# A change to a kernel

A Trainium2 kernel in raw Bass. Each change is traced through the code before it is run; then its result is given, and at the end why.

## The inputs

From the reference program:

~~~python
kernel_name = 'mk_adaln_attn_ffn_d1_seqx_r4_269f49'
~~~

The reference program's inputs, by name, type and shape:

~~~text
x: float32 [32, 64, 1024]
itok_B_0_15: int32 [32]
itok_B_1_7: int32 [32]
L0_cond_weights: float32 [16, 64, 64]
L0_attn_Wq: float32 [4096, 1024]
L0_attn_Wk: float32 [1024, 1024]
L0_attn_Wv: float32 [1024, 1024]
L0_attn_Wo: float32 [1024, 4096]
L0_attn_q_norm_w: float32 [128]
L0_attn_k_norm_w: float32 [128]
L0_cond2_weight: float32 [1024, 1024]
L0_cond2_bias: float32 [1024]
L0_cond2_lora_a_weights: float32 [8, 16, 1024]
L0_cond2_lora_b_weights: float32 [8, 1024, 16]
L0_cond2_scaling_factors: float32 [8]
L0_ffn_W_base: float32 [1024, 1024]
L0_ffn_b_base: float32 [1024]
L0_ffn_enc0: float32 [32, 1024]
L0_ffn_enc1: float32 [8, 1024]
L0_ffn_coefs0: float32 [3, 1024, 32]
L0_ffn_coefs1: float32 [3, 1024, 8]
L0_ffn_mask0: bool [3, 1024, 32]
L0_ffn_mask1: bool [3, 1024, 8]
~~~

## The kernel

This version passes the check below. Parts that the changes do not touch are left out, as marked.

~~~python
from collections import Counter
from contextlib import ExitStack
import math
import numpy as np
import concourse.bass as bass
from concourse import mybir
F32 = mybir.dt.float32
F32R = mybir.dt.float32r
I32 = mybir.dt.int32
U8 = mybir.dt.uint8
ALU = mybir.AluOpType
ACT = mybir.ActivationFunctionType
# ... lines 13 to 16 left out
HEADS, KV_HEADS, HD = 32, 8, 128
GROUP = HEADS // KV_HEADS
TOKENS = BATCH * SEQ
BLOCK = 512
TILES = BLOCK // P
BLOCKS = TOKENS // BLOCK
BPT = P // SEQ
WIDE = 512
UNIT_CHUNKS = 4
# ... lines 26 to 29 left out
MAINS = 4
# ... lines 31 to 36 left out
AT = dict(square=0.15, mean=1.3, scale=1.7,
          tq=2.8, tq_hi=3.4, tq_lo=3.9,
          s=4.8, s_add=5.5, s_exp=6.3, s_norm=6.4,
          tp=7.9, tp_hi=8, tp_lo=8.6,
# ... lines 41 to 47 stand in the diff
QUADS = {"11": 0, "21": 1, "12": 2, "22": 3}
LEFT = {"11": 0, "s3": 1, "12": 2, "s2": 1, "s1": 0, "22": 3, "s4": 2}
# ... lines 50 to 75 stand in the diff
        self.quarter, self.side = 0, {}
# ... lines 77 to 82 stand in the diff
    def add(self, stage, *key):
        self.count[stage] += 1
        self.number[stage, key] = self.count[stage]
        self.stages.append((stage, key))
    def fill(self, bank, stage, key, emptied_by):
        self.emptied[stage, key] = self.bank[bank]
        self.bank[bank] = emptied_by, key
# ... lines 90 to 95 stand in the diff
        self.main_before[stage, key] = self.main_left[bank]
        self.main_left[bank] = emptied_by
        return bank
# ... lines 99 to 105 left out
    def later(self, delay, work):
        self.at(self.quarter, delay, work)
    def at(self, base, delay, work):
        self.side.setdefault(base + delay, []).append(work)
    def tick(self):
        self.quarter += 1
        while self.side and min(self.side) <= self.quarter:
            for work in self.side.pop(min(self.side)):
                work()
class Order(Plan):
# ... lines 116 to 130 stand in the diff
        self.chunk, self.prepared_at = 0, self.preparations()
        self.first_tiles = [None, None]
        self.setup()
        self.blocks()
        self.stages_of = {}
        for stage, key in self.stages:
            self.stages_of.setdefault(stage, []).append(key)
    def setup(self):
# ... lines 139 to 143 left out
        for stage in ("coef_masked", "coef_two", "coef_three", "coef_scaled", "coef_hi", "coef_lo"):
# ... lines 145 to 152 left out
        for c in range(UNIT_CHUNKS):
            if c % 2 == 0:
                self.main("basis_mm", (c // 2,), ("even", ()) if c == 0 else ("wt", (1,)))
# ... lines 156 to 219 left out
        for stage in ("adidf", "admask", "gain_both", "gains"):
# ... lines 221 to 249 left out
    def product(self, n, u):
        self.main("weff_mm", (n, u), ("f_copy", (n, u)) if n < KT else ("beff_lo", (u,)))
        for c in range(UNIT_CHUNKS):
# ... lines 253 to 264 left out
    def gather(self, blk):
        for j in range(TILES * BPT):
            self.add("mixw_load", blk, j)
    def split_mix(self, blk, t):
        if t == tiles_of(blk)[0]:
# ... lines 270 to 272 left out
        self.x_before[blk, t] = self.x_left[t % 2]
        self.add("x_hi", blk, t)
        self.add("x_lo", blk, t)
    def mix(self, blk, t):
        for i, bank in enumerate(("qt", "s")):
            self.fill(bank, "mix_mm", (blk, t, i), "a_lo")
            self.bank[bank] = "a_lo", ("mix", blk, t, i)
            self.act("mix", blk, t, i)
        self.mixed = self.x_left[t % 2] = "mix_mm", (blk, t, 1)
    def act(self, of, blk, t, i):
        self.act_before[of, blk, t, i] = self.act_left[t]
        self.add("a_hi", of, blk, t, i)
        self.add("a_lo", of, blk, t, i)
    def preparations(self):
# ... lines 287 to 293 stand in the diff
        for n in range(len(self.chunks)):
            if n >= SLOTS:
                last = max(free[n - SLOTS] + AT["w_hi"], last + 1.8)
            out.append(last)
        return out
    def prepare(self, both=False):
        n = self.chunk
        self.chunk += 1
        u, c = self.chunks[n]
        kind, blk, number = self.units[u]
        if c == 0 and kind == "kv" and number == 0 and blk > 0:
# ... lines 305 to 309 left out
        else:
            self.later(AT["w_lo"] - AT["w_hi"], lambda: self.add("w_lo", n))
    def blocks(self):
        for n in range(SLOTS, len(self.chunks)):
            self.at(self.prepared_at[n], 0, self.prepare)
        for at, pair in ((0, 0), (28, 1)):
            self.right_factors(pair, at, 14)
        for pair in (2, 3):
            self.right_factors(pair, QUARTERS * (self.first_step["o", 0, pair - 2] + len(OPS)), 19)
        for u, unit in enumerate(self.units):
            if unit[0] == "o":
                self.left_factors(unit)
        for k, (u, i) in enumerate(self.steps):
            kind, blk, n = self.units[u]
            if k == 0:
                self.split_mix(0, 3)
            if k in (1, 2):
                self.mix(0, k + 1)
            if kind == "kv":
# ... lines 329 to 336 stand in the diff
            self.tick()
    def right_factors(self, pair, start, apart):
        def loads(c):
            for i in range(4):
                self.add(f"t_load{i}", pair, c)
        def stores(c):
            for i in range(4):
                self.add(f"t_store{i}", pair, c)
        for c in range(2):
            self.at(start + apart * c, 0.5, lambda c=c: loads(c))
            for i, stage in enumerate(("t1", "t2", "t3", "t4")):
                self.at(start + apart * c, 6 + 0.8 * i, lambda c=c, stage=stage: self.add(stage, pair, c))
# ... lines 349 to 373 stand in the diff
            self.add("mm", k, c)
            if c < QUARTERS - 1:
                self.tick()
    def kv_step(self, k):
# ... lines 378 to 381 left out
        def after_scale():
            self.add("gain", k)
            self.at(base, AT["tq"], transpose)
        def transpose():
            self.fill("qt", "key_t", (k,), "k_lo")
            self.at(base, AT["tq_hi"], lambda: self.add("k_hi", k))
            self.at(base, AT["tq_lo"], lambda: self.add("k_lo", k))
        self.norm(k, lambda: self.add("v_lo", k), after_scale)
    def norm(self, k, after_mean, after_scale):
        self.norm_no[k] = len(self.norms)
        self.norms.append(k)
# ... lines 393 to 399 left out
        self.later(AT["square"], lambda: self.add("square", k))
        self.later(AT["mean"], mean)
        self.later(AT["scale"], scale)
    def q_step(self, k, g, t):
# ... lines 404 to 407 left out
        def transpose():
            self.fill("qt", "query_t", (k,), "q_lo")
            self.at(base, AT["tq_hi"], q_hi)
            self.at(base, AT["tq_lo"], lambda: self.add("q_lo", k))
# ... lines 412 to 423 left out
        def transpose_p():
            self.fill("pt", "prob_t", (k,), "p_lo")
            self.at(base, AT["tp_hi"], lambda: self.add("p_hi", k))
            self.at(base, AT["tp_lo"], lambda: self.add("p_lo", k))
        def values():
            self.fill("pv", "pv", (k,), "heads")
            self.at(base, AT["v_hi"], heads)
        def heads():
            self.heads_before[k] = self.heads_left
            self.add("heads", k)
        def after_scale():
            for when, work in (("tq", transpose), ("s", scores), ("s_add", softmax), ("s_exp", lambda: self.add("exp", k)),
                               ("s_norm", normalise), ("tp", transpose_p), ("v", values)):
# ... lines 437 to 467 stand in the diff
            else:
                self.later(AT["out"], lambda tp=tp: self.add("c12", k, tp))
                if last_pair:
                    self.later(AT["out"] + AT["x1"], lambda tp=tp: self.transpose_x1(blk, lo[tp]))
        if last_pair and m == 3:
            self.later(2, lambda: self.add("fx_load0", blk))
        if last_pair and m == 4:
# ... lines 475 to 489 stand in the diff
            self.bank[bank] = "a_lo", ("x1", blk, t, i)
            self.act("x1", blk, t, i)
        self.add("biased_x", blk, t)
    def low_rank(self, blk, pair):
        self.fill("pt", "low_mm", (blk, pair), "low_masked")
        self.add("low_masked", blk, pair)
        self.queries_before["low", blk, pair] = self.queries_left
        self.add("low_hi", blk, pair)
        self.add("low_lo", blk, pair)
    def f_step(self, k, blk, u, t):
        self.wide(k, ("acc", (k, u)))
        self.tick()
        if u == 1:
            self.act_left[t] = self.queries_left = self.heads_left = "mm", (k, 3)
# ... lines 504 to 507 left out
        self.later(AT["add"], finish)
        if u == 1 and blk + 1 < BLOCKS:
            self.later(AT["reload"], lambda: self.add(f"x{t}", blk + 1))
            self.later(AT["mix_split"], lambda: self.split_mix(blk + 1, t))
            self.later(AT["mix"], lambda: self.mix(blk + 1, t))
DMA_STAGES = ("coefs", "masks", "mixidx", "const", "mixw_load", "first", "raw", "x", "out", "f_store",
              "t_load", "t_store", "fx_load", "fx_store")
# ... lines 515 to 518 left out
        self.eng, self.order, self.done, self.reached = eng, order, done, {}
    def wait_ge(self, stage, *key):
        n = self.order.number[stage, key] * (16 if is_dma(stage) else 1)
        if self.reached.get(stage, 0) < n:
            self.eng.wait_ge(self.done[stage], n)
            self.reached[stage] = n
def build_program(nc, d, out):
    order = Order()
    ctx = ExitStack()
    with ctx:
        end = [SBUF_START]
        def at(offset, name, shape, dt=F32):
            return nc.alloc_sbuf_tensor_at(name, shape, dt, offset=offset)
# ... lines 532 to 589 left out
        pt_bank = ctx.enter_context(nc.psum_tensor("pt_bank", [P, WIDE], F32))
# ... lines 591 to 593 left out
        t_scratch = nc.dram_tensor("t_scratch", [KV_HEADS // 2, 4, 2, P, CHUNK], F32).ap()
# ... lines 595 to 620 left out
        def wide(slot, kt):
            return half_chunk(setup, UNIT_CHUNKS * slot + kt // 2, kt % 2)
        weff_slot = 0, 1
        def setup_part(slot, c, part):
            return setup[:, UNIT_CHUNKS * slot + c, part, :]
        def ring_part(n, part):
# ... lines 627 to 638 stand in the diff
            if kind == "f":
                return f_scratch[number, c].rearrange("p j n -> p (j n)")
            return {"kv": d["wkv"], "q": d["wq"]}[kind][number][c]
# ... lines 642 to 648 stand in the diff
            return acc[:, 2 + i // 2, (i % 2) * WIDE:(i % 2 + 1) * WIDE]
        def stationary_raw(n):
            return acc[:, 2 + n, :] if n < 2 else raw[order.raw_of["w2", n]]
# ... lines 652 to 654 left out
            return ap.rearrange("p (h o) -> p h o", o=1).broadcast_to([P, heads, HD])
        def rows_of(b):
            return slice(b * SEQ, (b + 1) * SEQ)
# ... lines 658 to 670 stand in the diff
            return 2 if step(k)[0] == "kv" else GROUP
        def norm_tile(k):
            return qn[order.norm_no[k] % 2]
# ... lines 674 to 676 left out
        def transposed(k):
            return "key_t" if step(k)[0] == "kv" else "query_t"
        def kv_of(k):
            kind, blk, g, t = step(k)
            return order.first_step["kv", blk, g // 2] + order.steps[k][1]
        def last_heads(k):
            kind, blk, n, t = step(k)
            if n > 0:
                return order.first_step["q", blk, 2 * n - 1] + order.steps[k][1]
            if blk > 0:
                return order.first_step["q", blk - 1, KV_HEADS - 1] + tiles_of(blk - 1).index(t)
# ... lines 688 to 699 left out
        def _(eng):
# ... lines 701 to 707 left out
            for stage, key in order.stages:
# ... lines 709 to 713 left out
                elif stage == "mixw_load":
# ... lines 715 to 720 left out
                    which = eng.value_load(mixidx[0:1, blk * TILES * BPT + j:blk * TILES * BPT + j + 1], min_val=0, max_val=15)
                    eng.dma_start(mixw_raw[b * SEQ:(b + 1) * SEQ, t, b * SEQ:(b + 1) * SEQ],
                                  d["mix_w"][bass.ds(which, 1), :, :].rearrange("a c n -> (a c) n")).then_inc(done["mixw_load"], 16)
                elif stage.startswith("raw"):
# ... lines 725 to 735 left out
                    else:
                        u, c = order.chunks[what]
                        kind, blk, n = order.units[u]
# ... lines 739 to 746 stand in the diff
            w = Waits(eng, order, done)
            def products(bank, terms, start, stop, further=False):
                for n, (lh, ll, rh, rl) in enumerate(terms):
                    for m, (a, b) in enumerate(((lh, rh), (lh, rl), (ll, rh))):
# ... lines 751 to 753 left out
            def main(stage, *key):
                before = order.main_before[stage, key]
                if before is not None:
                    w.wait_ge(before[0], *before[1])
                return bank_of(stage, *key)
            def empty(stage, *key):
                if order.emptied[stage, key] is not None:
                    emptied, of = order.emptied[stage, key]
                    w.wait_ge(emptied, *of)
            def act_here(of, blk, t):
                w.wait_ge("a_hi", of, blk, t, 1)
                w.wait_ge("a_lo", of, blk, t, 1)
# ... lines 766 to 768 left out
            for stage, key in order.stages:
                if stage == "basis_mm":
                    c, = key
                    if c % 2 == 0:
                        bank = main("basis_mm", c // 2)
# ... lines 774 to 790 left out
                elif stage == "weff_mm":
# ... lines 792 to 800 left out
                    products(bank[:, :], terms, c == 0, c == UNIT_CHUNKS - 1).then_inc(done["weff_mm"], 1)
# ... lines 802 to 809 left out
                elif stage == "mix_mm":
# ... lines 811 to 821 left out
                    mm.then_inc(done["mix_mm"], 1)
                elif stage == "x1_t":
                    blk, t, i = key
                    empty("x1_t", blk, t, i)
                    last = KV_HEADS // 2 - 1
                    tp = tiles_of(blk).index(t) % 2
                    w.wait_ge("c21", o_step(blk, last, 5), tp)
                    w.wait_ge("v7_add", o_step(blk, last, 1), tp)
                    if t in tiles_of(blk)[0:2]:
                        w.wait_ge("c12", o_step(blk, last, 6), tp)
# ... lines 832 to 834 left out
                elif stage == "low_mm":
# ... lines 836 to 838 left out
                    act_here("x1", blk, 2 * pair + 1)
# ... lines 840 to 842 left out
                elif stage == "mm" and step(key[0])[0] == "o":
                    k, c = key
                    kind, blk, pair, m = step(k)
                    tp, c = divmod(c, 2)
                    use = OPS[m][2]
                    if c == 0:
# ... lines 849 to 856 stand in the diff
                        elif m == 4:
# ... lines 858 to 867 stand in the diff
                    weights_here(n)
                    terms = [(lefts[:, left_slot(k), 0, tp, 2 * c + j, :], lefts[:, left_slot(k), 1, tp, 2 * c + j, :],
                              *half_chunk(ring, n % SLOTS, j)) for j in range(2)]
                    products(bank[:, :], terms, c == 0 and m in (0, 1), c == 1, further=True).then_inc(done["mm"], 1)
                elif stage == "mm":
                    k, c = key
                    kind, blk, n, t = step(k)
                    chunk = chunk_of(k, c)
                    if c == 0:
                        bank = main("mm", k, 0)
                    act_here("x1" if kind == "f" else "mix", blk, t)
# ... lines 879 to 881 left out
                    if kind == "f" and c == QUARTERS - 1:
# ... lines 883 to 885 left out
                        terms.append((low_h[:, tile(t)], low_l[:, tile(t)], beff_hi[:, half_of(n)], beff_lo[:, half_of(n)]))
                    products(bank[:, :], terms, c == 0, c == QUARTERS - 1).then_inc(done["mm"], 1)
# ... lines 888 to 895 left out
                elif stage == "score":
                    k, = key
                    kind, blk, g, t = step(k)
# ... lines 899 to 919 left out
                elif stage == "pv":
                    k, = key
                    kind, blk, g, t = step(k)
# ... lines 923 to 932 left out
        def _(eng):
            w = Waits(eng, order, done)
            def copy(dst, src, stage):
                eng.activation(dst, src, ACT.Copy).then_inc(done[stage], 1)
# ... lines 937 to 940 left out
            for stage, key in order.stages:
# ... lines 942 to 968 left out
                elif stage == "stat_hi":
                    n, = key
                    if n < 2:
                        w.wait_ge(f"first{n}")
# ... lines 973 to 996 left out
                elif stage == "beff_hi":
                    u, = key
                    w.wait_ge("weff_mm", KT, u, 3)
                    copy(beff_hi[:, half_of(u)], bank_of("weff_mm", KT, u)[:, :], "beff_hi")
                elif stage == "bias_hi":
                    u, = key
                    w.wait_ge("bsum", u, 15)
                    copy(bias_parts[:, u, 0, :], qn[u][:, :], "bias_hi")
                elif stage == "loraa_hi":
                    copy(loraa_hi[:, :, :], raw_here(("lora_a",)).rearrange("p (k n) -> p k n", k=KT), "loraa_hi")
                elif stage == "mixw_hi":
                    blk, = key
                    w.wait_ge("mixw_load", blk, TILES * BPT - 1)
                    w.wait_ge("mixw_zero")
                    if order.mix_before[blk] is not None:
                        mixed, of = order.mix_before[blk]
                        w.wait_ge(mixed, *of)
                    copy(mixw_hi[:, :, :], mixw_raw[:, :, :], "mixw_hi")
                elif stage == "x_hi":
                    blk, t = key
                    w.wait_ge(f"x{t}", blk)
                    used, of = order.x_before[blk, t]
                    w.wait_ge(used, *of)
                    copy(x_halves(t)[0], acc[:, t, :], "x_hi")
                elif stage == "a_hi":
                    of, blk, t, i = key
                    w.wait_ge("mix_mm" if of == "mix" else "x1_t", blk, t, i)
                    left, by = order.act_before[of, blk, t, i]
                    w.wait_ge(left, *by)
                    copy(act_out(t, i)[0], act_banks[i][:, :].rearrange("p (k n) -> p k n", k=4), "a_hi")
                elif stage == "w_hi":
                    n, = key
                    src = raw_here(n)
                    if n < UNIT_CHUNKS:
                        w.wait_ge("weff_mm", KT, 0, n)
                    elif n < SLOTS:
                        w.wait_ge("weff_mm", KT, 1, n - UNIT_CHUNKS)
# ... lines 1034 to 1040 stand in the diff
                    copy(ring_part(n, 0), src, "w_hi")
                elif stage == "v_hi":
                    k, = key
# ... lines 1044 to 1048 left out
                    copy(v_hi[:, tile_of(k), :, :], norm_bank(k)[:, 2 * HD:4 * HD].rearrange("p (j n) -> p j n", j=2), "v_hi")
# ... lines 1050 to 1057 left out
                elif stage == "k_hi":
# ... lines 1059 to 1064 left out
                    copy(keys_out(k)[0], qt_bank[:, 0:2 * P].rearrange("p (j b n) -> p j b n", j=2, b=BPT), "k_hi")
                elif stage == "q_hi":
# ... lines 1067 to 1072 left out
                    copy(qt_hi[:, :, :, :].rearrange("p b h n -> p h b n"),
# ... lines 1074 to 1092 left out
                elif stage == "heads":
                    k, = key
                    kind, blk, g, t = step(k)
                    i = order.steps[k][1]
                    w.wait_ge("pv", k)
                    used, of = order.heads_before[k]
                    w.wait_ge(used, *of)
                    copy(quads[:, 2 * (g % 2) + i // 2, i % 2, :, :].rearrange("p h (b n) -> p b h n", b=BPT),
                         pv_bank[:, :, :].rearrange("p b (h n) -> p b h n", h=GROUP), "heads")
                elif stage == "op_hi":
                    k, = key
                    kind, blk, pair, m = step(k)
                    factor = OPS[m][0]
                    if factor[0] == "s":
                        w.wait_ge(factor, blk, pair)
                    else:
# ... lines 1109 to 1130 stand in the diff
                    w.wait_ge("mm", k, 2 * tp + 1)
                    if order.number["v7_add", key] > 2:
                        w.wait_ge("v7_add", *order.stages_of["v7_add"][order.number["v7_add", key] - 3])
# ... lines 1134 to 1148 stand in the diff
                    if c == 1:
                        w.wait_ge(f"t_store{i}", pair, 0)
                    elif pair == 1:
                        w.wait_ge(f"t_store{i}", 0, 1)
                    elif pair > 1:
                        w.wait_ge("mm", o_step(0, pair - 2, len(OPS) - 1), 3)
# ... lines 1155 to 1157 left out
                elif stage.startswith("t_store"):
                    pair, c = key
                    i = int(stage[-1])
                    name = next(t for t in SUM_AT if SUM_AT[t] == i)
# ... lines 1162 to 1167 left out
                elif stage == "low_hi":
                    blk, pair = key
                    w.wait_ge("low_masked", blk, pair)
                    left, of = order.queries_before["low", blk, pair]
                    w.wait_ge(left, *of)
                    copy(low_h[:, slice(2 * pair * P, (2 * pair + 2) * P)], prob[:, :], "low_hi")
        @block.vector
        def _(eng):
            w = Waits(eng, order, done)
            def low(dst, src, upper, stage, *key, of=None):
                w.wait_ge(of if of else stage[:-2] + "hi", *key)
                eng.tensor_tensor(dst, src, f32(upper), ALU.subtract).then_inc(done[stage], 1)
            def add(dst, a, b, stage):
                eng.tensor_tensor(dst, a, b, ALU.add).then_inc(done[stage], 1)
            for stage, key in order.stages:
# ... lines 1183 to 1273 left out
                elif stage == "a_lo":
                    of, blk, t, i = key
# ... lines 1276 to 1362 left out
                elif stage == "p_lo":
                    k, = key
                    w.wait_ge("p_hi", k)
                    for b in range(BPT):
                        rest = eng.tensor_tensor(pt_lo[rows_of(b), b, :], pt_bank[rows_of(b), 0:256], f32(pt_hi[rows_of(b), b, :]),
                                                 ALU.subtract)
                    rest.then_inc(done[stage], 1)
                elif stage == "s3":
                    blk, pair = key
                    for i in range(TILES):
                        w.wait_ge("heads", order.first_step["q", blk, 2 * pair] + i)
                    eng.tensor_tensor(quad("21"), quad("11"), quad("21"), ALU.subtract).then_inc(done[stage], 1)
                elif stage == "s2":
                    blk, pair = key
                    w.wait_ge("op_hi", o_step(blk, pair, 1))
                    w.wait_ge("op_lo", o_step(blk, pair, 1))
                    for i in (2, 3):
                        w.wait_ge("heads", order.first_step["q", blk, 2 * pair + 1] + i)
                    eng.tensor_tensor(quad("21"), quad("22"), quad("21"), ALU.subtract).then_inc(done[stage], 1)
                elif stage == "s1":
                    blk, pair = key
                    w.wait_ge("s2", blk, pair)
                    w.wait_ge("op_hi", o_step(blk, pair, 0))
                    w.wait_ge("op_lo", o_step(blk, pair, 0))
                    eng.tensor_tensor(quad("11"), quad("11"), quad("21"), ALU.add).then_inc(done[stage], 1)
                elif stage == "s4":
                    blk, pair = key
                    w.wait_ge("s2", blk, pair)
                    w.wait_ge("op_hi", o_step(blk, pair, 2))
                    w.wait_ge("op_lo", o_step(blk, pair, 2))
                    eng.tensor_tensor(quad("12"), quad("12"), quad("21"), ALU.subtract).then_inc(done[stage], 1)
                elif stage == "v7_add":
                    k, tp = key
                    kind, blk, pair, m = step(k)
                    t = tiles_of(blk)[2 + tp]
                    w.wait_ge("v7_out", k, tp)
                    if pair > 0:
                        w.wait_ge("c21", o_step(blk, pair - 1, 5), tp)
# ... lines 1401 to 1405 left out
                elif stage == "op_lo":
                    k, = key
                    low(lefts[:, left_slot(k), 1, :, :, :], quads[:, LEFT[OPS[step(k)[3]][0]], :, :, :], lefts[:, left_slot(k), 0, :, :, :],
                        stage, k)
                elif stage in SUM_AT:
# ... lines 1411 to 1427 left out
                elif stage in ("c11", "c22", "c21", "c12"):
                    k, tp = key
                    kind, blk, pair, m = step(k)
                    t = tiles_of(blk)[tp if stage[1] == "1" else 2 + tp]
                    cols = half_of(int(stage[2]) - 1)
                    w.wait_ge("mm", k, 2 * tp + 1)
# ... lines 1434 to 1441 stand in the diff
                    kind, blk, n, t = step(k)
                    w.wait_ge("mm", k, 3)
                    w.wait_ge("biased_x", blk, t)
                    add(acc[:, t, half_of(i)], norm_bank(k)[:, :], acc[:, t, half_of(i)], stage)
                elif stage == "low_masked":
                    blk, pair = key
                    w.wait_ge("low_mm", blk, pair)
                    before = [k for k, in order.stages_of["prob_t"] if k < order.first_step["f", blk, 0]]
                    w.wait_ge("prob_t", before[-1])
# ... lines 1451 to 1453 left out
                    first = blk * TILES * BPT + pair * n_batch
                    chosen = admask[:, first:first + n_batch].rearrange("p (b o) -> p b o", o=1).broadcast_to([P, n_batch, SEQ])
# ... lines 1456 to 1459 left out
                elif stage == "low_lo":
                    blk, pair = key
                    cols = slice(2 * pair * P, (2 * pair + 2) * P)
                    low(low_l[:, cols], prob[:, :], low_h[:, cols], stage, blk, pair)
        @block.gpsimd
        def _(eng):
            w = Waits(eng, order, done)
            for stage, key in order.stages:
# ... lines 1468 to 1477 left out
                elif stage in ("x0", "x1", "x2", "x3"):
# ... lines 1479 to 1482 left out
                    elif t < 2:
                        left, of = order.first_tiles[t]
                        w.wait_ge(left, *of)
                    else:
                        for left, of in order.stage_left:
                            w.wait_ge(left, *of)
                    eng.dma_start(acc[:, t, :], d["x"][blk * TILES + t]).then_inc(done[stage], 16)
# ... lines 1490 to 1497 left out
                elif stage in ("fx_load0", "fx_load1"):
# ... lines 1499 to 1502 left out
                    w.wait_ge("s4", blk, last)
                    w.wait_ge("op_lo", o_step(blk, last, 4 if i == 0 else 6))
# ... lines 1505 to 1510 left out
                elif stage.startswith("out"):
# ... lines 1512 to 1515 left out
                    eng.dma_start(out[blk * TILES + t], acc[:, t, :]).then_inc(done[stage], 16)
            for t in range(TILES):
                w.wait_ge(f"out{t}", BLOCKS - 1)
            for left, of in order.stage_left:
                w.wait_ge(left, *of)
# ... lines 1521 to 1527 left out
def _basis():
    n = DM
    at = np.arange(n // 2)
# ... lines 1531 to 1596 left out
~~~

## The check

Each version is built for the chip and then run in the instruction-level simulator with its race detector on. The run must end, and the outputs must be finite and agree with the reference within bounds. A version can fail by a data race, a semaphore race, a deadlock, NaN or inf, wrong values, a read of memory that it has not written, or a refusal by the build. The simulator fills memory that was never written with NaN and refuses most reads of bytes that still belong to an earlier tile.

## Change 1, to the kernel above

~~~diff
--- before.py
+++ after.py
@@ -41,7 +41,7 @@
           v=10, v_hi=10.7, v_lo=11.3,
           add=1.6,
           mix_split=7.4, mix=9.8, reload=5.1,
-          x1=1.0, low=4.0, out=0.6,
+          x1=2.2, low=4.0, out=0.6,
           w_hi=0.3, w_lo=0.9)
 OPS = (("11", "11", "a"), ("s3", "t3", "d"), ("12", "21", "a"), ("s2", "t2", "b"),
        ("s1", "t1", "e"), ("22", "t4", "b"), ("s4", "22", "e"))
@@ -50,26 +50,31 @@
 A_SLOTS = 3
 SUM_AT = {"t1": 1, "t2": 3, "t3": 0, "t4": 2}
 LEFT_AT = (dict(s3=-9, s2=-3, s1=2.6, s4=6.6, op=(-8, -6, -2, 4.4, 8.4, 12.4, 16.4)),
-           dict(s3=-4, s2=11.8, s1=12.8, s4=15, op=(-8, -2.8, 3.9, 12.6, 14.9, 16, 18)))
+           dict(s3=-9, s2=-1, s1=2.6, s4=6.6, op=(-7.6, -3.6, 0.4, 4.4, 8.4, 12.4, 16.4)))
 QUARTERS = 4
 PART_OF = [(n + 2) % TILES for n in range(KT + 1)]
 def units():
     out = []
     for blk in range(BLOCKS):
-        out.append(("kv", blk, 0))
-        for pair in range(KV_HEADS // 2):
-            out += [("q", blk, 2 * pair), ("q", blk, 2 * pair + 1)]
-            if pair + 1 < KV_HEADS // 2:
-                out.append(("kv", blk, pair + 1))
-            out.append(("o", blk, pair))
-        out += [("f", blk, 0), ("f", blk, 1)]
+        out += [("kv", blk, 0), ("q", blk, 0), ("q", blk, 1), ("kv", blk, 1), ("o", blk, 0),
+                ("q", blk, 2), ("q", blk, 3), ("kv", blk, 2), ("o", blk, 1),
+                ("q", blk, 4), ("q", blk, 5), ("kv", blk, 3), ("o", blk, 2),
+                ("q", blk, 6), ("q", blk, 7), ("p", blk, 2), ("o", blk, 3),
+                ("f", blk, 0), ("f", blk, 1)]
     return out
+def ops_of(unit):
+    kind, blk, pair = unit
+    if kind == "p":
+        return range(4, len(OPS))
+    return range(4 if pair == 2 else len(OPS))
 def tiles_of(blk):
     return (0, 1, 2, 3) if blk % 2 == 0 else (2, 3, 0, 1)
-def steps_of(kind):
-    return len(OPS) if kind == "o" else TILES
-def chunks_of(kind):
-    return 2 * len(OPS) if kind == "o" else UNIT_CHUNKS
+def is_o(unit):
+    return unit[0] in ("o", "p")
+def steps_of(unit):
+    return len(ops_of(unit)) if is_o(unit) else TILES
+def chunks_of(unit):
+    return 2 * len(ops_of(unit)) if is_o(unit) else UNIT_CHUNKS
 class Plan:
     def __init__(self):
         self.stages, self.count, self.number = [], Counter(), {}
@@ -77,6 +82,7 @@
         self.emptied = {}
         self.bank = {"qt": None, "s": None, "pt": None, "pv": None}
         self.mains, self.main_of, self.main_before, self.main_left = 0, {}, {}, [None] * MAINS
+        self.held = set()
         self.raw_of, self.raw_taken = {}, {}
         self.raws, self.raws_used = 0, RAWS + 2
         self.buffer = [None] * (RAWS + 2)
@@ -90,6 +96,8 @@
         self.add(stage, *key)
     def main(self, stage, key, emptied_by, bank=None):
         if bank is None:
+            while self.mains % MAINS in self.held:
+                self.mains += 1
             bank = self.mains % MAINS
             self.mains += 1
         self.main_of[stage, key] = bank
@@ -116,15 +124,21 @@
     def __init__(self):
         super().__init__()
         self.units = units()
-        self.steps = [(u, i) for u, unit in enumerate(self.units) for i in range(steps_of(unit[0]))]
+        self.steps = [(u, i) for u, unit in enumerate(self.units) for i in range(steps_of(unit))]
         self.first_step = {unit: next(k for k, (v, i) in enumerate(self.steps) if v == u) for u, unit in enumerate(self.units)}
-        self.chunks = [(u, c) for u, unit in enumerate(self.units) for c in range(chunks_of(unit[0]))]
+        self.chunks = [(u, c) for u, unit in enumerate(self.units) for c in range(chunks_of(unit))]
         self.chunk_no = {at: n for n, at in enumerate(self.chunks)}
         self.stores, self.stage_left, self.copies = 0, [], {}
         self.act_left, self.act_before = [None] * TILES, {}
         self.x_left, self.x_before = [("enc_mm", (1, 3, 1)), ("wt", (1,))], {}
         self.heads_left, self.heads_before = ("fx_store", ()), {}
-        self.x_even_left, self.left_before, self.kept_before = {}, {}, {}
+        self.kept_before = {}
+        self.op_steps = [k for k, (u, i) in enumerate(self.steps) if is_o(self.units[u])]
+        self.op = {}
+        for k in self.op_steps:
+            u, i = self.steps[k]
+            kind, blk, pair = self.units[u]
+            self.op[blk, pair, ops_of(self.units[u])[i]] = k
         self.queries_left, self.queries_before = None, {}
         self.norms, self.norm_no = [], {}
         self.mixed, self.mix_before = None, {}
@@ -287,7 +301,7 @@
         free, out, last = [], [], -math.inf
         for u, c in self.chunks:
             first = QUARTERS * self.first_step[self.units[u]]
-            if self.units[u][0] == "o":
+            if is_o(self.units[u]):
                 free.append(first + QUARTERS * (c // 2) + 2 + c % 2 + 1)
             else:
                 free.append(first + QUARTERS * (TILES - 1) + c + 1)
@@ -329,8 +343,8 @@
                 self.kv_step(k)
             elif kind == "q":
                 self.q_step(k, n, tiles_of(blk)[i])
-            elif kind == "o":
-                self.o_step(k, blk, n, i)
+            elif is_o(self.units[u]):
+                self.o_step(k, blk, n, ops_of(self.units[u])[i])
             else:
                 self.f_step(k, blk, n, tiles_of(blk + 1)[i])
         while self.side:
@@ -349,25 +363,20 @@
             self.at(start + apart * c, 9.7, lambda c=c: stores(c))
     def left_factors(self, unit):
         kind, blk, pair = unit
-        first = self.first_step[unit]
-        start, when = QUARTERS * first, LEFT_AT[pair == KV_HEADS // 2 - 1]
+        start, when = QUARTERS * self.first_step[unit], LEFT_AT[pair == KV_HEADS // 2 - 1]
         for name in ("s3", "s2", "s1", "s4"):
             self.at(start, when[name], lambda name=name: self.add(name, blk, pair))
-        self.kept_before[first] = "mix_mm", (blk, tiles_of(blk)[3], 1)
-        if pair > 0:
-            before = self.first_step["o", blk, pair - 1]
-            self.x_even_left[blk, pair] = "mm", (before + 5, 3)
-            self.left_before[first] = before + 6
-            self.left_before[first + 1] = before + 4
-            self.kept_before[first] = "v1_in", (before + 3, 1)
+        if pair == 0:
+            self.kept_before[blk, pair] = "mix_mm", (blk, tiles_of(blk)[3], 1)
         else:
-            self.x_even_left[blk, pair] = "mix_mm", (blk, tiles_of(blk)[2], 1)
-            if blk > 0:
-                before = self.first_step["o", blk - 1, KV_HEADS // 2 - 1]
-                self.left_before[first], self.left_before[first + 1] = before + 6, before + 4
+            self.kept_before[blk, pair] = "v1_in", (self.op[blk, pair - 1, 3], 1)
+        def rest(m):
+            self.add("op_lo", self.op[blk, pair, m])
+            if m == len(OPS) - 1:
+                self.heads_left = "op_lo", (self.op[blk, pair, m],)
         for m in range(len(OPS)):
-            self.at(start, when["op"][m], lambda m=m: self.add("op_hi", first + m))
-            self.at(start, when["op"][m] + 0.8, lambda m=m: self.add("op_lo", first + m))
+            self.at(start, when["op"][m], lambda m=m: self.add("op_hi", self.op[blk, pair, m]))
+            self.at(start, when["op"][m] + 0.8, lambda m=m: rest(m))
     def wide(self, k, emptied_by):
         self.main("mm", (k, 0), emptied_by)
         for c in range(QUARTERS):
@@ -437,31 +446,31 @@
                 self.at(base, AT[when], work)
         self.norm(k, lambda: None, after_scale)
     def o_step(self, k, blk, pair, m):
-        first = self.first_step["o", blk, pair]
+        op = [self.op[blk, pair, n] for n in range(len(OPS))]
         lo, hi = tiles_of(blk)[0:2], tiles_of(blk)[2:4]
         last_pair = pair == KV_HEADS // 2 - 1
-        use = OPS[m][2]
         for tp in range(2):
             if m == 0:
-                self.main("mm", (k, 2 * tp), ("c11", (first + 2, tp)))
-            elif use == "d":
-                self.main("mm", (k, 2 * tp), ("v7_out", (k, tp)))
+                self.main("mm", (k, 2 * tp), ("c11", (op[2], tp)))
+            elif m == 1:
+                self.held.add(self.main("mm", (k, 2 * tp), ("v7_out", (k, tp))))
             elif m == 4:
-                self.main("mm", (k, 2 * tp), ("c12", (first + 6, tp)))
+                self.main("mm", (k, 2 * tp), ("c12", (op[6], tp)))
             for c in range(2):
                 self.add("mm", k, 2 * tp + c)
                 self.tick()
             if m == 0:
                 self.later(AT["out"], lambda tp=tp: self.add("v1_out", k, tp))
             elif m == 1:
-                self.later(AT["out"], lambda tp=tp: self.v7(first, k, tp))
+                self.later(AT["out"], lambda tp=tp: self.v7(op, tp))
             elif m == 2:
                 self.later(AT["out"], lambda tp=tp: self.add("c11", k, tp))
             elif m == 3:
-                self.later(AT["out"], lambda tp=tp: self.add("u2", first + 4, tp))
+                self.later(AT["out"], lambda tp=tp: self.add("u2", op[4], tp))
             elif m == 4:
                 self.later(AT["out"], lambda tp=tp: self.add("c22", k, tp))
             elif m == 5:
+                self.held.discard(self.main_of["mm", (op[1], 2 * tp)])
                 self.later(AT["out"], lambda tp=tp: self.add("c21", k, tp))
                 if last_pair:
                     self.later(AT["out"] + AT["x1"], lambda tp=tp: self.transpose_x1(blk, hi[tp]))
@@ -475,15 +484,13 @@
             self.later(2, lambda: self.add("fx_load1", blk))
         if last_pair and m >= 5:
             self.later(AT["low"], lambda: self.low_rank(blk, (hi if m == 5 else lo)[0] // 2))
-        if m == len(OPS) - 1:
-            self.heads_left = "op_lo", (k,)
-            self.x_left = [("mm", (first + 5, 3)), ("v7_add", (first + 1, 1))]
-    def v7(self, first, k, tp):
-        self.add("v7_out", k, tp)
-        self.later(1.5, lambda: self.add("v7_add", k, tp))
-        k_b = first + 3
-        self.main("v1_in", (k_b, tp), ("c21", (first + 5, tp)), self.main_of["mm", (k, 2 * tp)])
-        self.add("v1_in", k_b, tp)
+        if last_pair and m == len(OPS) - 1:
+            self.x_left = [("mm", (k, 3)), ("v7_add", (op[1], 1))]
+    def v7(self, op, tp):
+        self.add("v7_out", op[1], tp)
+        self.later(1.5, lambda: self.add("v7_add", op[1], tp))
+        self.main("v1_in", (op[3], tp), ("c21", (op[5], tp)), self.main_of["mm", (op[1], 2 * tp)])
+        self.add("v1_in", op[3], tp)
     def transpose_x1(self, blk, t):
         for i, bank in enumerate(("qt", "s")):
             self.fill(bank, "x1_t", (blk, t, i), "a_lo")
@@ -627,12 +634,12 @@
             return ring[:, n % SLOTS, part, :]
         def chunk_of(k, c):
             u, i = order.steps[k]
-            return order.chunk_no[u, 2 * i + c % 2 if order.units[u][0] == "o" else c]
+            return order.chunk_no[u, 2 * i + c % 2 if is_o(order.units[u]) else c]
         def weight_source(n):
             u, c = order.chunks[n]
             kind, blk, number = order.units[u]
-            if kind == "o":
-                right = OPS[c // 2][1]
+            if kind in ("o", "p"):
+                right = OPS[ops_of(order.units[u])[c // 2]][1]
                 if right[0] == "t":
                     return t_scratch[number, int(right[1]) - 1, c % 2]
                 return d["wo"][number, ("11", "12", "21", "22").index(right), c % 2]
@@ -642,7 +649,7 @@
         def x_halves(t):
             return x_even if t % 2 == 0 else [x_odd[:, 0, :], x_odd[:, 1, :]]
         def left_slot(k):
-            return order.steps[k][1] % A_SLOTS
+            return order.op_steps.index(k) % A_SLOTS
         def quad(name):
             return quads[:, QUADS[name], :, :, :]
         def stage_tile(i):
@@ -658,13 +665,15 @@
         def step(k):
             u, i = order.steps[k]
             kind, blk, n = order.units[u]
-            return kind, blk, n, i if kind == "o" else tiles_of(blk + 1 if kind == "f" else blk)[i]
+            if is_o(order.units[u]):
+                return "o", blk, n, ops_of(order.units[u])[i]
+            return kind, blk, n, tiles_of(blk + 1 if kind == "f" else blk)[i]
         def tile_of(k):
             return step(k)[3]
         def bank_of(stage, *key):
             return main_bank[order.main_of[stage, key]]
         def o_step(blk, pair, m):
-            return order.first_step["o", blk, pair] + m
+            return order.op[blk, pair, m]
         def norm_bank(k):
             return bank_of("mm", k, 0)
         def norm_width(k):
@@ -739,8 +748,10 @@
                         if kind == "f":
                             for i in range(4):
                                 w.wait_ge(*order.stage_left[i][:1], *order.stage_left[i][1])
-                        elif kind == "o" and OPS[c // 2][1][0] == "t":
-                            w.wait_ge(f"t_store{SUM_AT[OPS[c // 2][1]]}", n, c % 2)
+                        elif is_o(order.units[u]):
+                            right = OPS[ops_of(order.units[u])[c // 2]][1]
+                            if right in SUM_AT:
+                                w.wait_ge(f"t_store{SUM_AT[right]}", n, c % 2)
                         load(what, weight_source(what))
         @block.tensor
         def _(eng):
@@ -849,8 +860,8 @@
                         if m in (0, 1):
                             bank = main("mm", k, 2 * tp)
                         elif m == 2:
-                            w.wait_ge("v1_out", k - 2, tp)
-                            bank = bank_of("mm", k - 2, 2 * tp)
+                            w.wait_ge("v1_out", o_step(blk, pair, 0), tp)
+                            bank = bank_of("mm", o_step(blk, pair, 0), 2 * tp)
                         elif m == 3:
                             w.wait_ge("v1_in", k, tp)
                             bank = bank_of("v1_in", k, tp)
@@ -858,10 +869,10 @@
                             w.wait_ge("u2", k, tp)
                             bank = bank_of("mm", k, 2 * tp)
                         elif m == 5:
-                            bank = bank_of("v1_in", k - 2, tp)
+                            bank = bank_of("v1_in", o_step(blk, pair, 3), tp)
                         else:
-                            w.wait_ge("c22", k - 2, tp)
-                            bank = bank_of("mm", k - 2, 2 * tp)
+                            w.wait_ge("c22", o_step(blk, pair, 4), tp)
+                            bank = bank_of("mm", o_step(blk, pair, 4), 2 * tp)
                     w.wait_ge("op_hi", k)
                     w.wait_ge("op_lo", k)
                     n = chunk_of(k, c)
@@ -1034,7 +1045,7 @@
                     else:
                         u, c = order.chunks[n - SLOTS]
                         unit = order.units[u]
-                        if unit[0] == "o":
+                        if is_o(unit):
                             w.wait_ge("mm", order.first_step[unit] + c // 2, 2 + c % 2)
                         else:
                             w.wait_ge("mm", order.first_step[unit] + TILES - 1, c)
@@ -1109,22 +1120,20 @@
                         group, half = divmod(QUADS[factor], 2)
                         for i in (2 * half, 2 * half + 1):
                             w.wait_ge("heads", order.first_step["q", blk, 2 * pair + group] + i)
-                    if m >= A_SLOTS:
-                        w.wait_ge("mm", k - A_SLOTS, 3)
-                    elif m == 2:
-                        w.wait_ge(*order.x_even_left[blk, pair][:1], *order.x_even_left[blk, pair][1])
-                    elif blk == 0:
-                        if pair > 0:
-                            w.wait_ge("mm", order.left_before[k], 3)
+                    before = order.op_steps.index(k) - A_SLOTS
+                    if before >= 0:
+                        w.wait_ge("mm", order.op_steps[before], 3)
+                    if blk == 0:
                         for i in range(4):
                             w.wait_ge(f"t_store{i}", min(pair + 1, 3), 1)
-                    else:
-                        w.wait_ge("mm", order.left_before[k], 3)
+                    w.wait_ge("mix_mm", blk, tiles_of(blk)[2], 1)
                     copy(lefts[:, left_slot(k), 0, :, :, :], quads[:, LEFT[factor], :, :, :], "op_hi")
                 elif stage == "v1_out":
                     k, tp = key
                     w.wait_ge("mm", k, 2 * tp + 1)
-                    w.wait_ge(*order.kept_before[k][:1], *order.kept_before[k][1])
+                    kind, blk, pair, m = step(k)
+                    used, of = order.kept_before[blk, pair]
+                    w.wait_ge(used, *of)
                     copy(kept[:, 0, tp, :], bank_of("mm", k, 2 * tp)[:, :], "v1_out")
                 elif stage == "v7_out":
                     k, tp = key
@@ -1134,15 +1143,18 @@
                     copy(kept[:, 1, tp, :], bank_of("mm", k, 2 * tp)[:, :], "v7_out")
                 elif stage == "v1_in":
                     k, tp = key
-                    w.wait_ge("v7_out", k - 2, tp)
-                    w.wait_ge("v1_out", k - 3, tp)
+                    kind, blk, pair, m = step(k)
+                    w.wait_ge("v7_out", o_step(blk, pair, 1), tp)
+                    w.wait_ge("v1_out", o_step(blk, pair, 0), tp)
                     copy(bank_of("v1_in", k, tp)[:, :], kept[:, 0, tp, :], "v1_in")
                 elif stage == "u2":
                     k, tp = key
-                    w.wait_ge("mm", k - 1, 2 * tp + 1)
+                    kind, blk, pair, m = step(k)
+                    before = o_step(blk, pair, 3)
+                    w.wait_ge("mm", before, 2 * tp + 1)
                     emptied, of = order.main_before["mm", (k, 2 * tp)]
                     w.wait_ge(emptied, *of)
-                    copy(bank_of("mm", k, 2 * tp)[:, :], bank_of("v1_in", k - 1, tp)[:, :], "u2")
+                    copy(bank_of("mm", k, 2 * tp)[:, :], bank_of("v1_in", before, tp)[:, :], "u2")
                 elif stage.startswith("t_load"):
                     pair, c = key
                     i = int(stage[-1])
@@ -1434,8 +1446,10 @@
                     w.wait_ge(f"x{t}", blk)
                     if stage[1] == "2":
                         w.wait_ge("v7_add", o_step(blk, pair, 1), tp)
-                    bank = {"c11": lambda: bank_of("mm", k - 2, 2 * tp), "c22": lambda: bank_of("mm", k, 2 * tp),
-                            "c21": lambda: bank_of("v1_in", k - 2, tp), "c12": lambda: bank_of("mm", k - 2, 2 * tp)}[stage]()
+                    if stage == "c21":
+                        bank = bank_of("v1_in", o_step(blk, pair, 3), tp)
+                    else:
+                        bank = bank_of("mm", o_step(blk, pair, 0 if stage == "c11" else 4), 2 * tp)
                     add(acc[:, t, cols], bank[:, :], acc[:, t, cols], stage)
                 elif stage == "acc":
                     k, i = key
~~~

### Trace

1. Hunks in order.
   - `AT`: `x1` goes from 1.0 to 2.2.
   - `LEFT_AT[1]`: new times for the last pair.
   - `units`: pair 2's products split into `("o", blk, 2)` (ops 0-3) and `("p", blk, 2)` (ops 4-6), with q 6 and q 7 between them. `ops_of`, `is_o`, `steps_of` and `chunks_of` follow.
   - `Plan.main`: skips banks in the new set `held`.
   - `Order.__init__`: adds `op_steps` and the map `op[blk, pair, m]`.
   - `preparations` and `blocks`: use `is_o`.
   - `left_factors`: `heads_left` is set when op 6's `op_lo` is added; `kept_before` is rekeyed.
   - `o_step`, `v7`: keys go through `op`; the banks of op 1 are held until op 5; `x_left` is set only by the last pair.
   - Helpers: `chunk_of`, `weight_source`, `left_slot` (global op index mod 3), `step`, `o_step`.
   - Loader, TensorE, ScalarE and VectorE: `k - 2` style keys become `o_step(...)`; `op_hi` waits change.

2. Names and indices. For unit p, `step(k)` returns `"o", blk, n, ops_of(...)[i]`, so the branch `step(key[0])[0] == "o"` takes its products. `chunk_of` uses the in-unit index i, and p has 2*3 = 6 chunks. Chunk c=0 gives `ops_of[0]` = 4, right factor "t1"; c=5 gives op 6, "22". The loader's `right in SUM_AT` covers t1 and t4. The `w_hi` reuse wait `first_step[unit] + c // 2, 2 + c % 2` names the right step for p. The indexing agrees.

3. Slots of `lefts`. Could the rotating slot be overwritten too early? `before = op_steps.index(k) - A_SLOTS`, then a wait on `mm` of that op, quarter 3. Pair 2's op 6 waits for op 3, which lies in the o part. Pair 3's op 0 waits for pair 2's op 4, in p. In block 1 the index starts at 28, slot 1, and waits for op 25. The possible alias with `x_even` is covered by the wait on `mix_mm` of `tiles_of(blk)[2]` on one side, and on the other by `x_left = [("mm", (k, 3)), ...]` at op 6, the last pair's last product. Closed by those waits.

4. `quads` over the split. Pair 2's op 6 has `op_lo` at start + 17.2, so `heads_left` is set there. The first `heads` of q 6 comes at about 16 + 4 + 10.7 = 30.7, hence `heads_before` names `op_lo` of op 6. The left factors of p are copied before q 6 overwrites the quads. For pair 3, q 7 ends at about -12, its last `heads` falls near -1.3, and s2 is at -1. Assuming the unprinted base is the end of the step, the order holds.

5. Staging of sums in block 0. `t_load` of pair 2 waits for `mm` of `o_step(0, 0, 6)`, and `op_hi` of pair 1 waits for `t_store` (2, 1). Stores come at 19 + 9.7 = 28.7 after o 0; the first `op_hi` of pair 1 comes at 48 - 8 = 40. In order.

6. Main banks. `MAINS = 4`. Op 0 takes two banks and op 1 takes the other two, which go into `held`. In unit o of pair 2 the held pair carries v7, then `v1_in` and op 3, and stays held until op 5 in p. The unheld pair is handed out during q 6 and q 7 by `self.main("mm", (k, 0), emptied_by)` in `wide`. Eight q steps cycle through two banks. Then op 4 in p calls `self.main("mm", (k, 2 * tp), ("c12", (op[6], tp)))` and gets those same two banks. Its `main_before` is therefore the emptying of a q 7 step's bank.

7. When is `u2` placed? At m == 3: `self.later(AT["out"], lambda tp=tp: self.add("u2", op[4], tp))`. That is 0.6 quarters after op 3's half. For pairs 0, 1 and 3, op 4 is the next step and its banks were released by c11 of op 2, so this works. For pair 2, op 3 ends unit o, so `u2` enters the stage list around quarters 15 to 17 of that unit, before or in q 6's first step. Op 4 lies eight steps (32 quarters) later.

8. What does `u2` wait for? ScalarE emits `w.wait_ge("mm", before, 2 * tp + 1)`, satisfied by op 3, then `emptied, of = order.main_before["mm", (k, 2 * tp)]` and `w.wait_ge(emptied, *of)` with k = op[4]. By step 6 this is the emptying stage of a q 7 step. Its name is in a left-out line, but its key is a q 7 step, so its count cannot be reached before that step's product has run.

9. Can q 7 get there while ScalarE stands at `u2`? Each engine walks `order.stages` in order, and a wait blocks what follows it on that engine. The Trainium skill states that each engine has its own instruction stream and that the ScalarE queue is strict FIFO. After `u2`, ScalarE still owes `q_hi` of q 6 step 0 (about 16 + 4 + 3.4 = 23.4), its `p_hi`, and `heads`. `q_hi` is a ScalarE copy that writes `qt_hi`, the score's operand, and `fill("qt", "query_t", (k,), "q_lo")` makes the next transpose wait for `q_lo`, which follows `q_hi`. On TensorE, the transposes and `score` (4.8 after the step) of q 6 step 0 stand before q 7's products. So TensorE stops in q 6 at a transpose or score, and q 7's banks are never filled or emptied.

10. Could the wait already be met? `Waits.wait_ge` skips only when this engine has reached n for that stage. The n for a q 7 step exceeds everything counted before q 6, so no skip occurs. Could op 4's bank have an earlier last user? Only two banks are unheld, and the eight q steps use both, so the last user is in q 7 for each tp. The cycle is: ScalarE `u2` → q 7 bank emptied → q 7 product → TensorE's q 6 transposes and scores → ScalarE `q_hi` after `u2`. It closes already in block 0.

11. Remaining places. `v1_in`, `c21` and op 5 use the held banks, which q 6 and q 7 never receive. `v1_out` waits for `v1_in` of the previous pair through `op[blk, pair - 1, 3]`. `c11` reads op 0's bank and `c12`/`c22` read op 4's. Nothing there fails earlier.

12. Weighing. Slots, quads, staging and held banks are ordered by printed waits. The `u2` of pair 2 is issued before q 6 yet waits for a bank that q 7 has still to use. This is independent of timing and occurs on every schedule, so the forecast is a deadlock in block 0, after pair 2's op 3.

Verdict before the run: it deadlocks (chance of passing: 4 in 100).

### Result

The version deadlocked.

~~~text
DeadlockException: Deadlock detected!
simulate(): machine quiescent with 10 timeline(s) still parked — deadlock:
  Core 0: DVE waits for ACT, ACT waits for DVE.
  Core 0: DVE is stuck at I-22318 (TensorTensor, kernel.py:1191): s_w_hi (Sem166) is 80 and must be >= 81. ACT I-17306 (Activation, kernel.py:947) would add 1, but comes 2 instructions after I-17303, where ACT is stuck; 367 more instructions would add to it.
  Core 0: ACT is stuck at I-17303 (Activation, kernel.py:947): s_scale (Sem182) is 40 and must be >= 47. DVE I-22327 (TensorTensor, kernel.py:1316) would add 1, but comes 5 instructions after I-22318, where DVE is stuck; 151 more instructions would add to it.
  Core 0: PL is stuck at I-27196 (EventSemaphore, just before kernel.py:1511): s_mean (Sem179) is 40 and must be >= 41. DVE I-22324 (TensorScalarPtr, kernel.py:1299) would add 1, but comes 3 instructions after I-22318, where DVE is stuck; 151 more instructions would add to it.
  Core 0: PE is stuck at I-4622 (EventSemaphore, just before kernel.py:905): s_scale (Sem182) is 40 and must be >= 41. DVE I-22327 (TensorTensor, kernel.py:1316) would add 1, but comes 5 instructions after I-22318, where DVE is stuck; 151 more i
~~~

## Trying a fix

Steps 7 to 10 found it: ACT's `s_scale` wait for 47 is `u2` of pair 2; 40 norms precede q 6, so 47 is q 7's third step. DVE's `s_w_hi` 81 sits behind it. The repair must place `u2` after q 7, before op 4.

~~~diff
--- before.py
+++ after.py
@@ -457,4 +457,6 @@
             elif m == 4:
                 self.main("mm", (k, 2 * tp), ("c12", (op[6], tp)))
+                if op[3] + 1 != k:
+                    self.add("u2", k, tp)
             for c in range(2):
                 self.add("mm", k, 2 * tp + c)
@@ -467,5 +469,6 @@
                 self.later(AT["out"], lambda tp=tp: self.add("c11", k, tp))
             elif m == 3:
-                self.later(AT["out"], lambda tp=tp: self.add("u2", op[4], tp))
+                if op[4] == k + 1:
+                    self.later(AT["out"], lambda tp=tp: self.add("u2", op[4], tp))
             elif m == 4:
                 self.later(AT["out"], lambda tp=tp: self.add("c22", k, tp))
~~~

For pair 2, `u2` now follows q 7's products in every engine's order. The second half's bank is released by `scale` at most 1.7 quarters into p, and `u2` comes after two ticks. The held bank keeps op 3's sum until op 5, and q 7's products leave the written-bits of op 4's bank set. The main risk is a later fault hidden so far, in the slots of `lefts`, the last pair's new times or a left-out line. Chance of passing: 80 in 100.

The patched version passed the check.

The run confirms that the deadlock is gone and no second fault shows; the patched version was not run on a chip. The patch cures the fault and keeps the split. The line that names `scale` as the emptying stage is left out, but the count of 47 and a patch that moves only pair 2's `u2` bear out that ACT stood at `u2`. The forecast's "at most 1.7 quarters into p" rests on left-out lines. "after q 7" is loose: the releasing `scale` suffices.

## Why change 1 failed

An in-order engine must not wait for a stage whose producers need a later instruction of that same engine. The rule comes from the code's one stage list, which each engine walks in order. Before the change op 4 followed op 3 at once, and its banks were released by `c11` of op 2, so nothing that `u2` awaited lay behind it.

A chip would hang too: the code emits these waits, and the Trainium skill gives ScalarE and VectorE strict FIFO queues (not run).

The trace in hindsight. The forecast was right, and steps 6 to 10 decided it. The cycle in step 10 through "ScalarE `q_hi` after `u2`" is a real dependency but not the link first met: DVE stops at `s_w_hi`, before the first `scale` of q 6, and TensorE waits for that `scale`. Step 8 left the emptying stage open because its line is left out; the result shows it to be `scale`. Step 3's alias with `x_even` and step 4's base of the `heads` times rest on left-out lines. The patched version keeps both and passed.

To carry over. When units are moved between two steps that share a bank handover, recompute which stage empties the bank, and check that nothing that stage needs stands behind the waiting instruction on its own in-order engine.
